# A change to a kernel

A Trainium2 kernel in Tile. Each change is traced through the code before it is run; then its result is given, and at the end why.

## The inputs

The reference program's inputs, by name, type and shape:

~~~text
L0_attn_x: float32 [4, 1024, 256]
L0_attn_W_xproj: float32 [130, 256]
L0_attn_dt_bias: float32 [2]
L0_attn_A_log: float32 [2]
L0_attn_D: float32 [2]
L0_ffn_w1: float32 [256, 1024]
L0_ffn_b1: float32 [1024]
L0_ffn_w2: float32 [1024, 256]
L0_ffn_b2: float32 [256]
L1_attn_Wqkv: float32 [256, 768]
L1_attn_bqkv: float32 [768]
L1_attn_Wout: float32 [256, 256]
L1_attn_bout: float32 [256]
L1_attn_omega: float32 [2, 16, 16, 32]
L1_attn_quad_nodes: float32 [2]
L1_attn_quad_weights: float32 [2]
L1_ffn_router_w: float32 [8, 256]
L1_ffn_expert_bias: float32 [8]
L1_ffn_w1: float32 [8, 512, 256]
L1_ffn_w3: float32 [8, 512, 256]
L1_ffn_w2: float32 [8, 256, 512]
L1_ffn_sw1: float32 [2, 512, 256]
L1_ffn_sw3: float32 [2, 512, 256]
L1_ffn_sw2: float32 [2, 256, 512]
~~~

## The kernel

This version passes the check below. Parts that the changes do not touch are left out, as marked.

~~~python
from contextlib import ExitStack
import numpy as np
import concourse.bass as bass
import concourse.tile as tile
from concourse import mybir
from concourse._compat import with_exitstack
from concourse.masks import make_identity, make_lower_triangular, make_upper_triangular
F32 = mybir.dt.float32
AF = mybir.ActivationFunctionType
ALU = mybir.AluOpType
AX = mybir.AxisListType
NO_SYNC = mybir.DependencyInfo(mybir.DependencyClass.NoSync, mybir.DependencyReason.DATA)
P = 128
NB, T, D = 4, 1024, 256
TB = 512
NT = TB // P
NBLK = NB * T // TB
KC = D // P
NST, NH1 = 64, 2
HID0 = 1024
NH, HD, NF = 16, 16, 64
NPR = NH // 2
V1 = HD + 1
NE, NSH, HID = 8, 2, 512
NTOK = NB * T
NSLOT = (2 * NTOK + NE * (P - 1)) // P
LN_EPS = 1e-5
CLIP_LO = float(np.exp(-20.0))
_VEC = {}
# ... lines 30 to 32 left out
]:
    _VEC[_name] = slice(_at, _at + _n)
    _at += _n
NVEC = _at
NCOL = HID0 // P + 2
PAIRS = [(0, 2), (1, 3), (4, 6), (5, 7)]
@with_exitstack
def two_layers(ctx: ExitStack, tc: tile.TileContext, x, vecs, cols, wx, w1, w2, wqkv, wout, obd, rw, moe, out):
    nc = tc.nc
    const = ctx.enter_context(tc.tile_pool(name="const", bufs=1))
    dram = ctx.enter_context(tc.tile_pool(name="dram", bufs=1, space=bass.MemoryType.DRAM))
    xp = ctx.enter_context(tc.tile_pool(name="xp", bufs=1))
    xtp = ctx.enter_context(tc.tile_pool(name="xtp", bufs=NBLK))
    sm = ctx.enter_context(tc.tile_pool(name="sm", bufs=2))
    psum = ctx.enter_context(tc.tile_pool(name="psum", bufs=8, space=bass.MemoryType.PSUM))
    def bank(name):
        return psum.tile([P, 512], F32, tag="bank", name=name)
    xv = x.rearrange("b (n c p) d -> (b n) p c d", c=NT, p=P)
    xs = [xp.tile([P, NT, D], F32, tag=f"x{i}", name=f"x{i}") for i in range(NBLK)]
    att_pool = tc.tile_pool(name="att", bufs=1)
    att = att_pool.__enter__()
    wx_sb = const.tile([P, KC, 2 + 2 * NST], F32, name="wx_sb")
    vec = const.tile([P, NVEC], F32, name="vec")
    col = const.tile([P, NCOL], F32, name="col")
    wqkv_sb = att.tile([P, KC, 3 * D], F32, name="wqkv_sb")
    wout_sb = att.tile([P, KC, D], F32, name="wout_sb")
    obd_sb = att.tile([P, NPR, P], F32, name="obd_sb")
    rw_sb = const.tile([P, KC, NE], F32, name="rw_sb")
    nc.sync.dma_start(out=xs[0], in_=xv[0])
    nc.sync.dma_start(out=wx_sb, in_=wx)
    nc.sync.dma_start(out=vec, in_=vecs.partition_broadcast(P))
    for i in range(1, NBLK):
        nc.sync.dma_start(out=xs[i], in_=xv[i])
    ident = const.tile([P, P], F32, name="ident")
    make_identity(nc, ident)
    mask_le = const.tile([P, P], F32, name="mask_le")
    make_upper_triangular(nc, mask_le)
    mask_gt = const.tile([P, P], F32, name="mask_gt")
    make_lower_triangular(nc, mask_gt, diag=False)
    ones = const.tile([P, P], F32, name="ones")
    nc.gpsimd.memset(ones, 1.0)
    mask_lt = const.tile([P, P], F32, name="mask_lt")
    make_upper_triangular(nc, mask_lt, diag=False)
    rev = const.tile([P, NE], F32, name="rev")
    for e in range(NE):
        nc.gpsimd.memset(rev[:, e : e + 1], float(NE - e))
    xg = dram.tile([NSLOT * P, D], F32, name="xg")
    yg = dram.tile([NSLOT * P, D], F32, name="yg")
    neg_a = const.tile([P, NH1], F32, name="neg_a")
    nc.scalar.activation(neg_a, vec[:, _VEC["A_log"]], AF.Exp)
    nc.vector.tensor_scalar_mul(neg_a, neg_a, -1.0)
    d_plus = const.tile([P, NH1], F32, name="d_plus")
    nc.vector.tensor_scalar_add(d_plus, vec[:, _VEC["D"]], 1.0)
    def rsqrt(v, shape, tag):
        s = sm.tile(shape, F32, tag=f"{tag}_s", name=f"{tag}_s")
        nc.scalar.activation(s, v, AF.Sqrt)
        r = sm.tile(shape, F32, tag=f"{tag}_r", name=f"{tag}_r")
        nc.vector.reciprocal(r, s)
        nc.vector.tensor_mul(r, r, v)
        nc.vector.tensor_add(s, s, r)
        nc.vector.tensor_scalar_mul(s, s, 0.5)
        nc.vector.reciprocal(r, s)
        return r
    def transposed(i):
        t = xtp.tile([P, KC, TB], F32, tag="xT", name=f"xT{i}")
        for c in range(KC):
            ps = bank(f"ps_t{i}_{c}")
            for j in range(NT):
                nc.tensor.transpose(ps[:, j * P : (j + 1) * P], xs[i][:, j, c * P : (c + 1) * P], ident)
            if c == 0:
                nc.vector.tensor_copy(t[:, c, :], ps)
            else:
                nc.scalar.copy(t[:, c, :], ps)
        return t
    def layernorm(i):
        st = sm.tile([P, NT, 6], F32, tag="ln_st", name=f"ln_st{i}")
        mv = sm.tile([P, NT, 2], F32, tag="ln_mv", name=f"ln_mv{i}")
        v = sm.tile([P, NT], F32, tag="ln_v", name=f"ln_v{i}")
        for j in range(NT):
            nc.vector.bn_stats(st[:, j, :], xs[i][:, j, :])
            nc.vector.bn_aggr(mv[:, j, :], st[:, j, :])
        nc.vector.tensor_scalar_add(v, mv[:, :, 1], LN_EPS)
        r = rsqrt(v, [P, NT], "ln")
        for j in range(NT):
            nc.vector.tensor_scalar(
                xs[i][:, j, :], xs[i][:, j, :], mv[:, j, 0:1], r[:, j : j + 1], ALU.subtract, ALU.mult
            )
    xT = [None] * NBLK
    def in_turns(steps):
        steps = list(steps)
        while steps:
            steps = [g for g in steps if next(g, g) is not g]
    def ssd_block(i, wk, states):
# ... lines 126 to 129 left out
        bcT = wk.tile([NST, 2, TB], F32, tag="bcT", name=f"bcT{i}", bufs=2)
# ... lines 131 to 141 left out
        ps = bank(f"ps_dtb{i}").rearrange("p (j n) -> p j n", j=NT)
# ... lines 143 to 151 left out
        dtb = wk.tile([P, NT, NH1 + NST], F32, tag="dtb", name=f"dtb{i}", bufs=2)
        nc.scalar.copy(dtb, ps[:, :, : NH1 + NST])
        yield
        def small(tag):
            return sm.tile([P, NT, NH1], F32, tag=f"ssd_{tag}", name=f"ssd_{tag}{i}")
        z, e, w, w2, q, dt, a = (small(t) for t in ("z", "e", "w", "w2", "q", "dt", "a"))
        bias = vec[:, _VEC["dt_bias"]].unsqueeze(1).to_broadcast([P, NT, NH1])
        nc.vector.tensor_add(z, dtb[:, :, :NH1], bias)
        nc.vector.scalar_tensor_tensor(e, z, -1.0, z, ALU.mult, ALU.max)
        nc.scalar.activation(e, e, AF.Exp, scale=-1.0)
        nc.vector.tensor_scalar_add(w, e, 2.0)
        nc.vector.reciprocal(w, w)
# ... lines 164 to 173 left out
        ps = bank(f"ps_cum{i}")
# ... lines 175 to 178 left out
        ex = sm.tile([P, 3, NT, NH1], F32, tag="ssd_ex", name=f"ssd_ex{i}")
# ... lines 180 to 183 left out
        for j in range(NT):
# ... lines 185 to 188 left out
            am = wk.tile([P, NH1, P], F32, tag="am", name=f"am{i}_{j}", bufs=4)
# ... lines 190 to 192 left out
            sc = wk.tile([P, P], F32, tag="sc", name=f"sc{i}_{j}", bufs=4)
            nc.vector.tensor_mul(sc, ps[:, :P], mask_le)
            dec = wk.tile([P, NH1, P], F32, tag="dec", name=f"dec{i}_{j}", bufs=4)
            nc.scalar.activation(dec.rearrange("p h l -> p (h l)"), ps[:, P : (1 + NH1) * P], AF.Exp)
            wt = wk.tile([P, NH1, P], F32, tag="wt", name=f"wt{i}_{j}", bufs=4)
# ... lines 198 to 211 left out
            if not last:
                ps_s = bank(f"ps_s{i}_{j}")
                bs = wk.tile([P, NH1, NST], F32, tag="bs", name=f"bs{i}_{j}", bufs=4)
# ... lines 215 to 223 left out
                new = wk.tile([NST, NH1, P], F32, tag="state", name=f"state{i}_{j}", bufs=4)
# ... lines 225 to 249 left out
        xT[i] = transposed(i)
    def ffn_block(i, wk, w1_sb, w2_sb):
        hT = wk.tile([P, HID0 // P, TB], F32, tag="hT", name=f"hT{i}", bufs=2)
        for m in range(HID0 // P):
            ps = bank(f"ps_h{i}_{m}")
            for k in range(KC):
                nc.tensor.matmul(
                    ps, w1_sb[:, k, m * P : (m + 1) * P], xT[i][:, k, :], start=(k == 0), stop=(k == KC - 1)
                )
            nc.scalar.activation(hT[:, m, :], ps, AF.Gelu, bias=col[:, m : m + 1])
        yield
        b2 = vec[:, _VEC["b2"]].unsqueeze(1).to_broadcast([P, NT, D])
        nc.gpsimd.tensor_add(xs[i], xs[i], b2)
        for jj in range(NT // 2):
            ps = bank(f"ps_f{i}_{jj}").rearrange("p (s d) -> p s d", s=2)
            for s in range(2):
                j = 2 * jj + s
                for m in range(HID0 // P):
                    nc.tensor.matmul(
                        ps[:, s, :],
                        hT[:, m, j * P : (j + 1) * P],
                        w2_sb[:, m, :],
                        start=(m == 0),
                        stop=(m == HID0 // P - 1),
                    )
            nc.vector.tensor_add(xs[i][:, 2 * jj : 2 * jj + 2, :], ps, xs[i][:, 2 * jj : 2 * jj + 2, :])
        yield
        layernorm(i)
        yield
        xT[i] = transposed(i)
    def attn_block(i, wk, kv, fscale, fcap, fbias, csq):
        qk = wk.tile([P, NT, 2 * D], F32, tag="qk", name=f"qk{i}", bufs=2)
        sq = wk.tile([P, NT, 2 * D], F32, tag="qkT", name=f"sq{i}", bufs=1)
        v1 = wk.tile([P, NT, NH * V1], F32, tag="v1", name=f"v1{i}", bufs=2)
        v1h = v1.rearrange("p j (h e) -> p j h e", e=V1)
        nc.gpsimd.memset(v1h[:, :, :, HD : HD + 1], 1.0)
        bq = vec[:, _VEC["bqkv"]]
        for j in range(NT):
            tok = slice(j * P, (j + 1) * P)
            ps = [bank(f"ps_qkv{i}_{j}_{s}") for s in range(2)]
            for s, c0, n in ((0, 0, 2 * D), (1, 2 * D, D)):
                for k in range(KC):
# ... lines 292 to 306 left out
        ss = sm.tile([P, NT * 2 * NH], F32, tag="ss", name=f"ss{i}")
# ... lines 308 to 313 left out
        qkT = wk.tile([P, 4, TB], F32, tag="qkT", name=f"qkT{i}", bufs=1)
# ... lines 315 to 324 left out
        for f in range(NPR):
            for s, fts in ((1, kf), (0, qf)):
                ps = bank(f"ps_p{i}_{f}_{s}")
                nc.tensor.matmul(ps, obd_sb[:, f, :], qkT[:, 2 * s + f // 4, :], start=True, stop=True)
                ft = wk.tile([P, TB], F32, tag="qkf", name=f"{'qk'[s]}f{i}_{f}", bufs=4 * NPR)
# ... lines 330 to 332 left out
                if s == 0:
                    nc.vector.tensor_scalar(ft, ft, CLIP_LO, csq, ALU.max, ALU.mult)
                else:
                    nc.vector.tensor_scalar_max(ft, ft, CLIP_LO)
        yield
        bout = vec[:, _VEC["bout"]].unsqueeze(1).to_broadcast([P, NT, D])
        nc.gpsimd.tensor_add(xs[i], xs[i], bout)
        for j in range(NT):
            tok = slice(j * P, (j + 1) * P)
            first, last = i % 2 == 0 and j == 0, i % 2 == 1 and j == NT - 1
            sc = []
            for g in range(2):
# ... lines 345 to 352 left out
                t = wk.tile([P, 8, P], F32, tag="sc", name=f"sc{i}_{j}_{g}", bufs=2)
# ... lines 354 to 377 left out
            if not last:
                kt = wk.tile([P, NPR, P], F32, tag="kt", name=f"kt{i}_{j}", bufs=1)
# ... lines 380 to 397 left out
            den = sm.tile([P, NH], F32, tag="den", name=f"den{i}_{j}")
            nc.vector.tensor_scalar_max(den.unsqueeze(2), oh[:, :, HD : HD + 1], 1e-6)
            nc.vector.reciprocal(den, den)
            o = wk.tile([P, D], F32, tag="o", name=f"o{i}_{j}", bufs=2)
# ... lines 402 to 407 left out
            oT = wk.tile([P, KC, P], F32, tag="oT", name=f"oT{i}_{j}", bufs=2)
# ... lines 409 to 412 left out
            nc.vector.tensor_add(xs[i][:, j, :], ps[:, :D], xs[i][:, j, :])
            yield
        layernorm(i)
        yield
        xT[i] = transposed(i)
    def router(i):
        shape = [P, NT, NE]
        at = slice(i * NT, (i + 1) * NT)
        def small(tag, width=NE):
            return sm.tile([P, NT, width], F32, tag=f"rt_{tag}", name=f"rt_{tag}{i}")
        ps = bank(f"ps_r{i}")[:, : NT * NE].rearrange("p (j e) -> p j e", e=NE)
        for j in range(NT):
            for k in range(KC):
                nc.tensor.matmul(
                    ps[:, j, :], xT[i][:, k, j * P : (j + 1) * P], rw_sb[:, k, :], start=(k == 0), stop=(k == KC - 1)
                )
        lg = small("lg")
        nc.vector.tensor_add(lg, ps, vec[:, _VEC["rb"]].unsqueeze(1).to_broadcast(shape))
        revb = rev.unsqueeze(1).to_broadcast(shape)
        tops = []
        for n in range(2):
            m, eq, pos = small(f"m{n}", 1), small(f"eq{n}"), small(f"pos{n}", 1)
            nc.vector.tensor_reduce(m, lg, AX.X, ALU.max)
            nc.vector.tensor_tensor(eq, lg, m.to_broadcast(shape), ALU.is_equal)
            nc.vector.tensor_mul(eq, eq, revb)
            nc.vector.tensor_reduce(pos, eq, AX.X, ALU.max)
            nc.vector.tensor_tensor(hot[:, n, at, :], eq, pos.to_broadcast(shape), ALU.is_equal)
            if n == 0:
                nc.vector.scalar_tensor_tensor(lg, hot[:, 0, at, :], -3.0e38, lg, ALU.mult, ALU.add)
            tops.append(m)
        e, r = small("e", 1), small("r", 1)
        nc.vector.tensor_sub(e, tops[1], tops[0])
        nc.scalar.activation(e, e, AF.Exp)
        nc.vector.tensor_scalar_add(r, e, 1.0)
        nc.vector.reciprocal(wgt[:, 0, at].unsqueeze(2), r)
        nc.vector.tensor_mul(wgt[:, 1, at].unsqueeze(2), e, wgt[:, 0, at].unsqueeze(2))
        sel = small("sel")
        nc.vector.tensor_add(sel, hot[:, 0, at, :], hot[:, 1, at, :])
        for j in range(NT):
            t = i * NT + j
            nc.vector.tensor_add(ahead[:, t + 1, :], ahead[:, t, :], sel[:, j, :])
        ps = bank(f"ps_pl{i}")[:, : NT * NE]
        nc.tensor.matmul(ps, mask_lt, sel.rearrange("p j e -> p (j e)"), start=True, stop=False)
        nc.tensor.matmul(ps, ones, ahead[:, at, :].rearrange("p j e -> p (j e)"), start=False, stop=True)
        nc.vector.tensor_copy(place[:, at, :].rearrange("p j e -> p (j e)"), ps)
    def dispatch(wk):
        ps = bank("ps_n")[:, :NE]
        nc.tensor.matmul(ps, ones, ahead[:, NTOK // P, :], start=True, stop=True)
        n_e = sm.tile([P, NE], F32, name="n_e")
        nc.vector.tensor_copy(n_e, ps)
        full = wk.tile([P, NE, NTOK // P], F32, name="full")
        nc.vector.tensor_tensor(full, n_e.unsqueeze(2).to_broadcast([P, NE, NTOK // P]), step128, ALU.is_gt)
        run = [sm.tile([P, 2 * NE], F32, name=f"run{n}") for n in range(2)]
        for r in run:
            nc.vector.memset(r, 0.0)
        nc.vector.tensor_reduce(run[0][:, NE + 1 :], full[:, : NE - 1, :], AX.X, ALU.add)
        for s, n in enumerate((1, 2, 4)):
            a, b = run[s % 2], run[(s + 1) % 2]
            nc.vector.tensor_add(b[:, NE:], a[:, NE:], a[:, NE - n : 2 * NE - n])
        first = run[1][:, NE:]
        after = wk.tile([1, NSLOT, NE - 1], F32, name="after")
        nc.vector.tensor_tensor(
            after, tile_no[:, :, 1:], first[:1, 1:].unsqueeze(1).to_broadcast([1, NSLOT, NE - 1]), ALU.is_ge
        )
        own = wk.tile([1, NSLOT], F32, name="own")
        nc.vector.tensor_reduce(own, after, AX.X, ALU.add)
        nc.vector.tensor_copy(whose, own)
        base = sm.tile([P, NE], F32, name="base")
        nc.vector.tensor_scalar_mul(base, first, float(P))
        shape = [P, NTOK // P, NE]
        at = wk.tile(shape, F32, name="at")
        nc.vector.tensor_add(at, place, base.unsqueeze(1).to_broadcast(shape))
        for n in range(2):
            mine = wk.tile(shape, F32, tag="mine", name=f"mine{n}", bufs=2)
            nc.vector.tensor_mul(mine, hot[:, n], at)
            sf = wk.tile([P, NTOK // P], F32, tag="sf", name=f"sf{n}", bufs=2)
            nc.vector.tensor_reduce(sf, mine, AX.X, ALU.add)
            nc.vector.tensor_copy(slot[:, n, :], sf)
        for i in range(NBLK):
            for j in range(NT):
                for n in range(2):
                    t = i * NT + j
                    ins = nc.gpsimd.indirect_dma_start(
                        out=xg,
                        out_offset=bass.IndirectOffsetOnAxis(ap=slot[:, n, t : t + 1], axis=0),
                        in_=xs[i][:, j, :],
                        in_offset=None,
                    )
                    tc.declare_no_dep(ins.ins, group="sent", reason="disjoint rows")
                    tc.add_to_no_dep_group("sent", ins.ins)
    def shared_block(i, n, w, wk):
        gT = wk.tile([P, HID // P, TB], F32, tag="gT", name=f"gT{n}_{i}", bufs=2)
        for m in range(HID // P):
            ps = [bank(f"ps_g{n}_{i}_{m}_{s}") for s in range(2)]
            for s in range(2):
                for k in range(KC):
                    nc.tensor.matmul(
                        ps[s],
                        w[:, 2 * s + k, m * P : (m + 1) * P],
                        xT[i][:, k, :],
                        start=(k == 0),
                        stop=(k == KC - 1),
                    )
            sl = wk.tile([P, TB], F32, tag="sl", name=f"sl{n}_{i}_{m}", bufs=3)
            nc.scalar.activation(sl, ps[0], AF.Silu)
            nc.vector.tensor_mul(gT[:, m, :], sl, ps[1])
        w2e = w[:, 4:6, :].rearrange("p a (b d) -> p (a b) d", d=D)
        for j in range(NT):
            ps = bank(f"ps_e{n}_{i}_{j}")
            for m in range(HID // P):
                nc.tensor.matmul(
                    ps[:, :D], gT[:, m, j * P : (j + 1) * P], w2e[:, m, :], start=(m == 0), stop=(m == HID // P - 1)
                )
            x_j = xs[i][:, j, :]
            nc.vector.tensor_add(x_j, ps[:, :D], x_j)
    def slot_tile(s, w13, w2, wk, ends):
        (load,), (e,) = nc.values_load_multi_w_load_instructions(
            whose[:1, s : s + 1], engines=[mybir.EngineType.PE], min_val=0, max_val=NE - 1
        )
        if len(ends) > 1:
            tc.add_manual_dep(load.ins, ends[-2].name, NO_SYNC, reason="few registers")
        xe = wk.tile([P, D], F32, tag="xe", name=f"xe{s}", bufs=4)
        nc.sync.dma_start(out=xe, in_=xg[s * P : (s + 1) * P, :])
        ps = bank(f"ps_xe{s}")
        for c in range(KC):
            nc.tensor.transpose(ps[:, c * P : (c + 1) * P], xe[:, c * P : (c + 1) * P], ident)
        xeT = wk.tile([P, KC, P], F32, tag="xeT", name=f"xeT{s}", bufs=3)
        nc.scalar.copy(xeT.rearrange("p c t -> p (c t)"), ps[:, :D])
        pg = [bank(f"ps_ge{s}_{a}") for a in range(2)]
        for a in range(2):
            for k in range(KC):
                nc.tensor.matmul(
                    pg[a],
                    xeT[:, k, :],
                    w13[:, bass.ds(e * (4 * HID) + (2 * a + k) * HID, HID)],
                    start=(k == 0),
                    stop=(k == KC - 1),
                )
        se = wk.tile([P, HID], F32, tag="se", name=f"se{s}", bufs=2)
        nc.scalar.activation(se, pg[0], AF.Silu)
        ge = wk.tile([P, HID], F32, tag="ge", name=f"ge{s}", bufs=2)
        nc.vector.tensor_mul(ge, se, pg[1])
        ps = bank(f"ps_gT{s}")
        for m in range(HID // P):
            nc.tensor.transpose(ps[:, m * P : (m + 1) * P], ge[:, m * P : (m + 1) * P], ident)
        geT = wk.tile([P, HID // P, P], F32, tag="geT", name=f"geT{s}", bufs=2)
        nc.vector.tensor_copy(geT.rearrange("p m t -> p (m t)"), ps)
        ps = bank(f"ps_ye{s}")
        for m in range(HID // P):
            mm = nc.tensor.matmul(
                ps[:, :D],
                geT[:, m, :],
                w2[:, bass.ds(e * (2 * HID) + m * D, D)],
                start=(m == 0),
                stop=(m == HID // P - 1),
            )
        ends.append(mm.ins)
        ye = wk.tile([P, D], F32, tag="ye", name=f"ye{s}", bufs=3)
        nc.scalar.copy(ye, ps[:, :D])
        nc.sync.dma_start(out=yg[s * P : (s + 1) * P, :], in_=ye)
    def combine_block(i, wk):
        for j in range(NT):
            t = i * NT + j
            for n in range(2):
                y = wk.tile([P, D], F32, tag="y", name=f"y{t}_{n}", bufs=8)
                nc.gpsimd.indirect_dma_start(
                    out=y,
                    out_offset=None,
                    in_=yg,
                    in_offset=bass.IndirectOffsetOnAxis(ap=slot[:, n, t : t + 1], axis=0),
                )
                x_j = xs[i][:, j, :]
                nc.vector.scalar_tensor_tensor(x_j, y, wgt[:, n, t : t + 1], x_j, ALU.mult, ALU.add)
        layernorm(i)
        nc.sync.dma_start(out=out.rearrange("b (n c p) d -> (b n) p c d", c=NT, p=P)[i], in_=xs[i])
    with tc.tile_pool(name="z", bufs=1) as wk:
        zero = wk.tile([P, 1024], F32, name="zero")
        nc.gpsimd.memset(zero, 0.0)
        rows = xg.rearrange("(p n) d -> p (n d)", p=P)
        for c in range(0, NSLOT * D, 1024):
            n = min(1024, NSLOT * D - c)
            nc.scalar.dma_start(out=rows[:, c : c + n], in_=zero[:, :n])
    with tc.tile_pool(name="l0", bufs=1) as wk:
        w1_sb = wk.tile([P, KC, HID0], F32, name="w1_sb")
        w2_sb = wk.tile([P, HID0 // P, D], F32, name="w2_sb")
        nc.sync.dma_start(out=col, in_=cols)
        nc.sync.dma_start(out=w1_sb, in_=w1)
        nc.sync.dma_start(out=w2_sb, in_=w2)
        nc.sync.dma_start(out=wqkv_sb, in_=wqkv)
        nc.sync.dma_start(out=obd_sb, in_=obd)
        nc.sync.dma_start(out=wout_sb, in_=wout)
        nc.sync.dma_start(out=rw_sb, in_=rw)
        states = [None] * NB
        for pair in PAIRS:
            in_turns(ssd_block(i, wk, states) for i in pair)
        for pair in PAIRS:
            in_turns(ffn_block(i, wk, w1_sb, w2_sb) for i in pair)
    with tc.tile_pool(name="l1a", bufs=1) as wk:
        node, weight = col[:, NCOL - 2 : NCOL - 1], col[:, NCOL - 1 : NCOL]
        fscale = const.tile([P, 1], F32, name="fscale")
        fcap = const.tile([P, 1], F32, name="fcap")
        fbias = const.tile([P, 1], F32, name="fbias")
        csq = const.tile([P, 1], F32, name="csq")
        v, s, r = (sm.tile([P, 1], F32, tag=f"nd_{t}", name=f"nd_{t}") for t in "vsr")
# ... lines 617 to 627 left out
        for pair in PAIRS:
            for i in pair:
                if i % 2 == 0:
                    kvs[i // 2] = wk.tile([P, NPR, 2 * V1], F32, tag="kv", name=f"kv{i}", bufs=2)
                    nc.gpsimd.memset(kvs[i // 2], 0.0)
            in_turns(attn_block(i, wk, kvs[i // 2], fscale, fcap, fbias, csq) for i in pair)
    att_pool.__exit__(None, None, None)
    rt = ctx.enter_context(tc.tile_pool(name="rt", bufs=1))
    step128 = rt.tile([P, NE, NTOK // P], F32, name="step128")
    nc.gpsimd.iota(
        step128, [[0, NE], [P, NTOK // P]], base=0, channel_multiplier=0, allow_small_or_imprecise_dtypes=True
    )
    tile_no = rt.tile([1, NSLOT, NE], F32, name="tile_no")
    nc.gpsimd.iota(
        tile_no, [[1, NSLOT], [0, NE]], base=0, channel_multiplier=0, allow_small_or_imprecise_dtypes=True
    )
    hot = rt.tile([P, 2, NTOK // P, NE], F32, name="hot")
    wgt = rt.tile([P, 2, NTOK // P], F32, name="wgt")
    ahead = rt.tile([P, NTOK // P + 1, NE], F32, name="ahead")
    nc.gpsimd.memset(ahead[:, 0, :], 0.0)
    place = rt.tile([P, NTOK // P, NE], F32, name="place")
    slot = rt.tile([P, 2, NTOK // P], mybir.dt.int32, name="slot")
    whose = rt.tile([1, NSLOT], mybir.dt.int32, name="whose")
    with tc.tile_pool(name="l1w", bufs=1) as wk:
        w13 = wk.tile([P, NE * 4 * HID], F32, name="w13")
        for e in range(NE):
            nc.sync.dma_start(
                out=w13[:, e * 4 * HID : (e + 1) * 4 * HID], in_=moe[NSH + e, :, :4, :].rearrange("p a h -> p (a h)")
            )
        with tc.tile_pool(name="l1s", bufs=1) as ws:
            for i in range(NBLK):
                router(i)
            dispatch(ws)
            for n in range(NSH):
                w = ws.tile([P, 6, HID], F32, tag="w", name=f"w{n}", bufs=1)
                nc.sync.dma_start(out=w, in_=moe[n])
                for i in range(NBLK):
                    shared_block(i, n, w, ws)
        with tc.tile_pool(name="l1e", bufs=1) as ws:
            w2e = ws.tile([P, NE * 2 * HID], F32, name="w2e")
            for e in range(NE):
                nc.sync.dma_start(
                    out=w2e[:, e * 2 * HID : (e + 1) * 2 * HID],
                    in_=moe[NSH + e, :, 4:, :].rearrange("p a h -> p (a h)"),
                )
            ends = []
            for s in range(NSLOT):
                slot_tile(s, w13, w2e, ws, ends)
        with tc.tile_pool(name="l1c", bufs=1) as ws:
            for i in range(NBLK):
                combine_block(i, ws)
def _rows(w):
    w = np.asarray(w)
    return w.reshape(-1, P, w.shape[-1]).transpose(1, 0, 2)
def _layout(g):
    omega = g["L1_attn_omega"]
    obd = np.zeros((P, NPR, P), omega.dtype)
# ... lines 685 to 687 left out
    nodes, weights = (np.tile(np.repeat(g[f"L1_attn_quad_{k}"], 32), 2)[:, None] for k in ("nodes", "weights"))
    def expert(w1, w3, w2):
        return np.concatenate([_rows(w1.T), _rows(w3.T), _rows(w2.T).reshape(P, 2, HID)], axis=1)
    f = {k: g[f"L1_ffn_{k}"] for k in ("w1", "w3", "w2", "sw1", "sw3", "sw2")}
    moe = [expert(f["sw1"][i], f["sw3"][i], f["sw2"][i]) for i in range(NSH)]
# ... lines 693 to 711 left out
def kernel(**inputs):
# ... lines 713 to 716 left out
    args = [
        nc.dram_tensor(f"in_{k}", a.shape, mybir.dt.from_np(a.dtype), kind="ExternalInput").ap()
        for k, a in arrays.items()
    ]
    out = nc.dram_tensor("out", (NB, T, D), F32, kind="ExternalOutput").ap()
# ... lines 722 to 726 left out
~~~

## The check

Each version is built for the chip and then run in the instruction-level simulator with its race detector on. The run must end, and the outputs must be finite and agree with the reference within bounds. A version can fail by a data race, a semaphore race, a deadlock, NaN or inf, wrong values, a read of memory that it has not written, or a refusal by the build. The simulator fills memory that was never written with NaN and refuses most reads of bytes that still belong to an earlier tile. Tile gives a tile its slot at its first write; tiles of one tag take their slots in the order in which the code first writes them, while other ready work may be reordered; a deadlock over slots is found when the kernel is built.

## Change 1, to the kernel above

~~~diff
--- before.py
+++ after.py
@@ -34,6 +34,9 @@
     _VEC[_name] = slice(_at, _at + _n)
     _at += _n
 NVEC = _at
+NVEC0 = _VEC["bqkv"].start
+def _later(name):
+    return slice(_VEC[name].start - NVEC0, _VEC[name].stop - NVEC0)
 NCOL = HID0 // P + 2
 PAIRS = [(0, 2), (1, 3), (4, 6), (5, 7)]
 @with_exitstack
@@ -42,7 +45,9 @@
     const = ctx.enter_context(tc.tile_pool(name="const", bufs=1))
     dram = ctx.enter_context(tc.tile_pool(name="dram", bufs=1, space=bass.MemoryType.DRAM))
     xp = ctx.enter_context(tc.tile_pool(name="xp", bufs=1))
-    xtp = ctx.enter_context(tc.tile_pool(name="xtp", bufs=NBLK))
+    xtp = ctx.enter_context(tc.tile_pool(name="xtp", bufs=NBLK // 2))
+    xtq_pool = tc.tile_pool(name="xtq", bufs=NBLK // 2, side="right")
+    xtq = xtq_pool.__enter__()
     sm = ctx.enter_context(tc.tile_pool(name="sm", bufs=2))
     psum = ctx.enter_context(tc.tile_pool(name="psum", bufs=8, space=bass.MemoryType.PSUM))
     def bank(name):
@@ -51,8 +56,11 @@
     xs = [xp.tile([P, NT, D], F32, tag=f"x{i}", name=f"x{i}") for i in range(NBLK)]
     att_pool = tc.tile_pool(name="att", bufs=1)
     att = att_pool.__enter__()
-    wx_sb = const.tile([P, KC, 2 + 2 * NST], F32, name="wx_sb")
-    vec = const.tile([P, NVEC], F32, name="vec")
+    l0_pool = tc.tile_pool(name="l0", bufs=1)
+    wk = l0_pool.__enter__()
+    wx_sb = wk.tile([P, KC, 2 + 2 * NST], F32, name="wx_sb")
+    vec0 = wk.tile([P, NVEC0], F32, name="vec0")
+    vec = const.tile([P, NVEC - NVEC0], F32, name="vec")
     col = const.tile([P, NCOL], F32, name="col")
     wqkv_sb = att.tile([P, KC, 3 * D], F32, name="wqkv_sb")
     wout_sb = att.tile([P, KC, D], F32, name="wout_sb")
@@ -60,7 +68,7 @@
     rw_sb = const.tile([P, KC, NE], F32, name="rw_sb")
     nc.sync.dma_start(out=xs[0], in_=xv[0])
     nc.sync.dma_start(out=wx_sb, in_=wx)
-    nc.sync.dma_start(out=vec, in_=vecs.partition_broadcast(P))
+    nc.sync.dma_start(out=vec0, in_=vecs[:NVEC0].partition_broadcast(P))
     for i in range(1, NBLK):
         nc.sync.dma_start(out=xs[i], in_=xv[i])
     ident = const.tile([P, P], F32, name="ident")
@@ -78,11 +86,17 @@
         nc.gpsimd.memset(rev[:, e : e + 1], float(NE - e))
     xg = dram.tile([NSLOT * P, D], F32, name="xg")
     yg = dram.tile([NSLOT * P, D], F32, name="yg")
+    hot = const.tile([P, 2, NTOK // P, NE], F32, name="hot")
+    wgt = const.tile([P, 2, NTOK // P], F32, name="wgt")
+    ahead = const.tile([P, NTOK // P + 1, NE], F32, name="ahead")
+    nc.gpsimd.memset(ahead[:, 0, :], 0.0)
+    slot = const.tile([P, 2, NTOK // P], mybir.dt.int32, name="slot")
+    whose = const.tile([1, NSLOT], mybir.dt.int32, name="whose")
     neg_a = const.tile([P, NH1], F32, name="neg_a")
-    nc.scalar.activation(neg_a, vec[:, _VEC["A_log"]], AF.Exp)
+    nc.scalar.activation(neg_a, vec0[:, _VEC["A_log"]], AF.Exp)
     nc.vector.tensor_scalar_mul(neg_a, neg_a, -1.0)
     d_plus = const.tile([P, NH1], F32, name="d_plus")
-    nc.vector.tensor_scalar_add(d_plus, vec[:, _VEC["D"]], 1.0)
+    nc.vector.tensor_scalar_add(d_plus, vec0[:, _VEC["D"]], 1.0)
     def rsqrt(v, shape, tag):
         s = sm.tile(shape, F32, tag=f"{tag}_s", name=f"{tag}_s")
         nc.scalar.activation(s, v, AF.Sqrt)
@@ -94,7 +108,7 @@
         nc.vector.reciprocal(r, s)
         return r
     def transposed(i):
-        t = xtp.tile([P, KC, TB], F32, tag="xT", name=f"xT{i}")
+        t = (xtq if i < NBLK // 2 else xtp).tile([P, KC, TB], F32, tag="xT", name=f"xT{i}")
         for c in range(KC):
             ps = bank(f"ps_t{i}_{c}")
             for j in range(NT):
@@ -155,7 +169,7 @@
         def small(tag):
             return sm.tile([P, NT, NH1], F32, tag=f"ssd_{tag}", name=f"ssd_{tag}{i}")
         z, e, w, w2, q, dt, a = (small(t) for t in ("z", "e", "w", "w2", "q", "dt", "a"))
-        bias = vec[:, _VEC["dt_bias"]].unsqueeze(1).to_broadcast([P, NT, NH1])
+        bias = vec0[:, _VEC["dt_bias"]].unsqueeze(1).to_broadcast([P, NT, NH1])
         nc.vector.tensor_add(z, dtb[:, :, :NH1], bias)
         nc.vector.scalar_tensor_tensor(e, z, -1.0, z, ALU.mult, ALU.max)
         nc.scalar.activation(e, e, AF.Exp, scale=-1.0)
@@ -258,7 +272,7 @@
                 )
             nc.scalar.activation(hT[:, m, :], ps, AF.Gelu, bias=col[:, m : m + 1])
         yield
-        b2 = vec[:, _VEC["b2"]].unsqueeze(1).to_broadcast([P, NT, D])
+        b2 = vec0[:, _VEC["b2"]].unsqueeze(1).to_broadcast([P, NT, D])
         nc.gpsimd.tensor_add(xs[i], xs[i], b2)
         for jj in range(NT // 2):
             ps = bank(f"ps_f{i}_{jj}").rearrange("p (s d) -> p s d", s=2)
@@ -283,7 +297,7 @@
         v1 = wk.tile([P, NT, NH * V1], F32, tag="v1", name=f"v1{i}", bufs=2)
         v1h = v1.rearrange("p j (h e) -> p j h e", e=V1)
         nc.gpsimd.memset(v1h[:, :, :, HD : HD + 1], 1.0)
-        bq = vec[:, _VEC["bqkv"]]
+        bq = vec[:, _later("bqkv")]
         for j in range(NT):
             tok = slice(j * P, (j + 1) * P)
             ps = [bank(f"ps_qkv{i}_{j}_{s}") for s in range(2)]
@@ -335,7 +349,7 @@
                 else:
                     nc.vector.tensor_scalar_max(ft, ft, CLIP_LO)
         yield
-        bout = vec[:, _VEC["bout"]].unsqueeze(1).to_broadcast([P, NT, D])
+        bout = vec[:, _later("bout")].unsqueeze(1).to_broadcast([P, NT, D])
         nc.gpsimd.tensor_add(xs[i], xs[i], bout)
         for j in range(NT):
             tok = slice(j * P, (j + 1) * P)
@@ -415,6 +429,8 @@
         layernorm(i)
         yield
         xT[i] = transposed(i)
+        yield
+        router(i)
     def router(i):
         shape = [P, NT, NE]
         at = slice(i * NT, (i + 1) * NT)
@@ -427,7 +443,7 @@
                     ps[:, j, :], xT[i][:, k, j * P : (j + 1) * P], rw_sb[:, k, :], start=(k == 0), stop=(k == KC - 1)
                 )
         lg = small("lg")
-        nc.vector.tensor_add(lg, ps, vec[:, _VEC["rb"]].unsqueeze(1).to_broadcast(shape))
+        nc.vector.tensor_add(lg, ps, vec[:, _later("rb")].unsqueeze(1).to_broadcast(shape))
         revb = rev.unsqueeze(1).to_broadcast(shape)
         tops = []
         for n in range(2):
@@ -451,17 +467,28 @@
         for j in range(NT):
             t = i * NT + j
             nc.vector.tensor_add(ahead[:, t + 1, :], ahead[:, t, :], sel[:, j, :])
-        ps = bank(f"ps_pl{i}")[:, : NT * NE]
-        nc.tensor.matmul(ps, mask_lt, sel.rearrange("p j e -> p (j e)"), start=True, stop=False)
-        nc.tensor.matmul(ps, ones, ahead[:, at, :].rearrange("p j e -> p (j e)"), start=False, stop=True)
-        nc.vector.tensor_copy(place[:, at, :].rearrange("p j e -> p (j e)"), ps)
     def dispatch(wk):
+        step128 = wk.tile([P, NTOK // P], F32, name="step128")
+        nc.gpsimd.iota(
+            step128, [[P, NTOK // P]], base=0, channel_multiplier=0, allow_small_or_imprecise_dtypes=True
+        )
+        tile_no = wk.tile([1, NSLOT], F32, name="tile_no")
+        nc.gpsimd.iota(tile_no, [[1, NSLOT]], base=0, channel_multiplier=0, allow_small_or_imprecise_dtypes=True)
+        shape = [P, NTOK // P, NE]
+        sel = wk.tile(shape, F32, name="sel")
+        nc.vector.tensor_add(sel, hot[:, 0], hot[:, 1])
+        place = bank("ps_pl")[:, : NTOK // P * NE]
+        nc.tensor.matmul(place, ones, ahead[:, : NTOK // P, :].rearrange("p j e -> p (j e)"), start=True, stop=False)
+        nc.tensor.matmul(place, mask_lt, sel.rearrange("p j e -> p (j e)"), start=False, stop=True)
         ps = bank("ps_n")[:, :NE]
         nc.tensor.matmul(ps, ones, ahead[:, NTOK // P, :], start=True, stop=True)
         n_e = sm.tile([P, NE], F32, name="n_e")
         nc.vector.tensor_copy(n_e, ps)
         full = wk.tile([P, NE, NTOK // P], F32, name="full")
-        nc.vector.tensor_tensor(full, n_e.unsqueeze(2).to_broadcast([P, NE, NTOK // P]), step128, ALU.is_gt)
+        wide = [P, NE, NTOK // P]
+        nc.vector.tensor_tensor(
+            full, n_e.unsqueeze(2).to_broadcast(wide), step128.unsqueeze(1).to_broadcast(wide), ALU.is_gt
+        )
         run = [sm.tile([P, 2 * NE], F32, name=f"run{n}") for n in range(2)]
         for r in run:
             nc.vector.memset(r, 0.0)
@@ -472,16 +499,18 @@
         first = run[1][:, NE:]
         after = wk.tile([1, NSLOT, NE - 1], F32, name="after")
         nc.vector.tensor_tensor(
-            after, tile_no[:, :, 1:], first[:1, 1:].unsqueeze(1).to_broadcast([1, NSLOT, NE - 1]), ALU.is_ge
+            after,
+            tile_no.unsqueeze(2).to_broadcast([1, NSLOT, NE - 1]),
+            first[:1, 1:].unsqueeze(1).to_broadcast([1, NSLOT, NE - 1]),
+            ALU.is_ge,
         )
         own = wk.tile([1, NSLOT], F32, name="own")
         nc.vector.tensor_reduce(own, after, AX.X, ALU.add)
         nc.vector.tensor_copy(whose, own)
         base = sm.tile([P, NE], F32, name="base")
         nc.vector.tensor_scalar_mul(base, first, float(P))
-        shape = [P, NTOK // P, NE]
         at = wk.tile(shape, F32, name="at")
-        nc.vector.tensor_add(at, place, base.unsqueeze(1).to_broadcast(shape))
+        nc.vector.tensor_add(at, place.rearrange("p (t e) -> p t e", e=NE), base.unsqueeze(1).to_broadcast(shape))
         for n in range(2):
             mine = wk.tile(shape, F32, tag="mine", name=f"mine{n}", bufs=2)
             nc.vector.tensor_mul(mine, hot[:, n], at)
@@ -500,76 +529,101 @@
                     )
                     tc.declare_no_dep(ins.ins, group="sent", reason="disjoint rows")
                     tc.add_to_no_dep_group("sent", ins.ins)
-    def shared_block(i, n, w, wk):
-        gT = wk.tile([P, HID // P, TB], F32, tag="gT", name=f"gT{n}_{i}", bufs=2)
-        for m in range(HID // P):
-            ps = [bank(f"ps_g{n}_{i}_{m}_{s}") for s in range(2)]
-            for s in range(2):
+    def shared_blocks(jobs, wk):
+        def hidden(i, n, w):
+            gT = wk.tile([P, HID // P, TB], F32, tag="gT", name=f"gT{n}_{i}", bufs=2)
+            for m in range(HID // P):
+                ps = [bank(f"ps_g{n}_{i}_{m}_{s}") for s in range(2)]
+                for s in range(2):
+                    for k in range(KC):
+                        nc.tensor.matmul(
+                            ps[s],
+                            w[:, 2 * s + k, m * P : (m + 1) * P],
+                            xT[i][:, k, :],
+                            start=(k == 0),
+                            stop=(k == KC - 1),
+                        )
+                sl = wk.tile([P, TB], F32, tag="sl", name=f"sl{n}_{i}_{m}", bufs=2)
+                nc.scalar.activation(sl, ps[0], AF.Silu)
+                nc.vector.tensor_mul(gT[:, m, :], sl, ps[1])
+            return gT
+        def output(i, n, w, gT):
+            w2e = w[:, 4:6, :].rearrange("p a (b d) -> p (a b) d", d=D)
+            for jj in range(NT // 2):
+                ps = bank(f"ps_e{n}_{i}_{jj}").rearrange("p (s d) -> p s d", s=2)
+                for s in range(2):
+                    j = 2 * jj + s
+                    for m in range(HID // P):
+                        nc.tensor.matmul(
+                            ps[:, s, :],
+                            gT[:, m, j * P : (j + 1) * P],
+                            w2e[:, m, :],
+                            start=(m == 0),
+                            stop=(m == HID // P - 1),
+                        )
+                x_j = xs[i][:, 2 * jj : 2 * jj + 2, :]
+                nc.vector.tensor_add(x_j, ps, x_j)
+        due = None
+        for job in jobs:
+            gT = hidden(*job)
+            if due:
+                output(*due)
+            due = (*job, gT)
+        output(*due)
+    def slot_tiles(w13, w2, wk):
+        xeT, ge, geT, of = {}, {}, {}, {}
+        def turn(s):
+            xe = wk.tile([P, D], F32, tag="xe", name=f"xe{s}", bufs=4)
+            nc.sync.dma_start(out=xe, in_=xg[s * P : (s + 1) * P, :])
+            ps = bank(f"ps_xe{s}")
+            for c in range(KC):
+                nc.tensor.transpose(ps[:, c * P : (c + 1) * P], xe[:, c * P : (c + 1) * P], ident)
+            xeT[s] = wk.tile([P, KC, P], F32, tag="xeT", name=f"xeT{s}", bufs=2)
+            nc.scalar.copy(xeT[s].rearrange("p c t -> p (c t)"), ps[:, :D])
+        def hidden(s):
+            e = of[s] = nc.tensor.value_load(whose[:1, s : s + 1], min_val=0, max_val=NE - 1)
+            pg = [bank(f"ps_ge{s}_{a}") for a in range(2)]
+            for a in range(2):
                 for k in range(KC):
                     nc.tensor.matmul(
-                        ps[s],
-                        w[:, 2 * s + k, m * P : (m + 1) * P],
-                        xT[i][:, k, :],
+                        pg[a],
+                        xeT[s][:, k, :],
+                        w13[:, bass.ds(e * (4 * HID) + (2 * a + k) * HID, HID)],
                         start=(k == 0),
                         stop=(k == KC - 1),
                     )
-            sl = wk.tile([P, TB], F32, tag="sl", name=f"sl{n}_{i}_{m}", bufs=3)
-            nc.scalar.activation(sl, ps[0], AF.Silu)
-            nc.vector.tensor_mul(gT[:, m, :], sl, ps[1])
-        w2e = w[:, 4:6, :].rearrange("p a (b d) -> p (a b) d", d=D)
-        for j in range(NT):
-            ps = bank(f"ps_e{n}_{i}_{j}")
+            se = wk.tile([P, HID], F32, tag="se", name=f"se{s}", bufs=2)
+            nc.scalar.activation(se, pg[0], AF.Silu)
+            ge[s] = wk.tile([P, HID], F32, tag="ge", name=f"ge{s}", bufs=2)
+            nc.vector.tensor_mul(ge[s], se, pg[1])
+        def turn_hidden(s):
+            ps = bank(f"ps_gT{s}")
+            for m in range(HID // P):
+                nc.tensor.transpose(ps[:, m * P : (m + 1) * P], ge[s][:, m * P : (m + 1) * P], ident)
+            geT[s] = wk.tile([P, HID // P, P], F32, tag="geT", name=f"geT{s}", bufs=2)
+            nc.vector.tensor_copy(geT[s].rearrange("p m t -> p (m t)"), ps)
+        def output(s):
+            ps = bank(f"ps_ye{s}")
             for m in range(HID // P):
                 nc.tensor.matmul(
-                    ps[:, :D], gT[:, m, j * P : (j + 1) * P], w2e[:, m, :], start=(m == 0), stop=(m == HID // P - 1)
-                )
-            x_j = xs[i][:, j, :]
-            nc.vector.tensor_add(x_j, ps[:, :D], x_j)
-    def slot_tile(s, w13, w2, wk, ends):
-        (load,), (e,) = nc.values_load_multi_w_load_instructions(
-            whose[:1, s : s + 1], engines=[mybir.EngineType.PE], min_val=0, max_val=NE - 1
-        )
-        if len(ends) > 1:
-            tc.add_manual_dep(load.ins, ends[-2].name, NO_SYNC, reason="few registers")
-        xe = wk.tile([P, D], F32, tag="xe", name=f"xe{s}", bufs=4)
-        nc.sync.dma_start(out=xe, in_=xg[s * P : (s + 1) * P, :])
-        ps = bank(f"ps_xe{s}")
-        for c in range(KC):
-            nc.tensor.transpose(ps[:, c * P : (c + 1) * P], xe[:, c * P : (c + 1) * P], ident)
-        xeT = wk.tile([P, KC, P], F32, tag="xeT", name=f"xeT{s}", bufs=3)
-        nc.scalar.copy(xeT.rearrange("p c t -> p (c t)"), ps[:, :D])
-        pg = [bank(f"ps_ge{s}_{a}") for a in range(2)]
-        for a in range(2):
-            for k in range(KC):
-                nc.tensor.matmul(
-                    pg[a],
-                    xeT[:, k, :],
-                    w13[:, bass.ds(e * (4 * HID) + (2 * a + k) * HID, HID)],
-                    start=(k == 0),
-                    stop=(k == KC - 1),
-                )
-        se = wk.tile([P, HID], F32, tag="se", name=f"se{s}", bufs=2)
-        nc.scalar.activation(se, pg[0], AF.Silu)
-        ge = wk.tile([P, HID], F32, tag="ge", name=f"ge{s}", bufs=2)
-        nc.vector.tensor_mul(ge, se, pg[1])
-        ps = bank(f"ps_gT{s}")
-        for m in range(HID // P):
-            nc.tensor.transpose(ps[:, m * P : (m + 1) * P], ge[:, m * P : (m + 1) * P], ident)
-        geT = wk.tile([P, HID // P, P], F32, tag="geT", name=f"geT{s}", bufs=2)
-        nc.vector.tensor_copy(geT.rearrange("p m t -> p (m t)"), ps)
-        ps = bank(f"ps_ye{s}")
-        for m in range(HID // P):
-            mm = nc.tensor.matmul(
-                ps[:, :D],
-                geT[:, m, :],
-                w2[:, bass.ds(e * (2 * HID) + m * D, D)],
-                start=(m == 0),
-                stop=(m == HID // P - 1),
-            )
-        ends.append(mm.ins)
-        ye = wk.tile([P, D], F32, tag="ye", name=f"ye{s}", bufs=3)
-        nc.scalar.copy(ye, ps[:, :D])
-        nc.sync.dma_start(out=yg[s * P : (s + 1) * P, :], in_=ye)
+                    ps[:, :D],
+                    geT[s][:, m, :],
+                    w2[:, bass.ds(of[s] * (2 * HID) + m * D, D)],
+                    start=(m == 0),
+                    stop=(m == HID // P - 1),
+                )
+            ye = wk.tile([P, D], F32, tag="ye", name=f"ye{s}", bufs=2)
+            nc.scalar.copy(ye, ps[:, :D])
+            nc.sync.dma_start(out=yg[s * P : (s + 1) * P, :], in_=ye)
+        turn(0)
+        for s in range(NSLOT):
+            hidden(s)
+            if s > 0:
+                output(s - 1)
+            if s < NSLOT - 1:
+                turn(s + 1)
+            turn_hidden(s)
+        output(NSLOT - 1)
     def combine_block(i, wk):
         for j in range(NT):
             t = i * NT + j
@@ -585,28 +639,29 @@
                 nc.vector.scalar_tensor_tensor(x_j, y, wgt[:, n, t : t + 1], x_j, ALU.mult, ALU.add)
         layernorm(i)
         nc.sync.dma_start(out=out.rearrange("b (n c p) d -> (b n) p c d", c=NT, p=P)[i], in_=xs[i])
-    with tc.tile_pool(name="z", bufs=1) as wk:
-        zero = wk.tile([P, 1024], F32, name="zero")
-        nc.gpsimd.memset(zero, 0.0)
-        rows = xg.rearrange("(p n) d -> p (n d)", p=P)
-        for c in range(0, NSLOT * D, 1024):
-            n = min(1024, NSLOT * D - c)
-            nc.scalar.dma_start(out=rows[:, c : c + n], in_=zero[:, :n])
-    with tc.tile_pool(name="l0", bufs=1) as wk:
-        w1_sb = wk.tile([P, KC, HID0], F32, name="w1_sb")
-        w2_sb = wk.tile([P, HID0 // P, D], F32, name="w2_sb")
-        nc.sync.dma_start(out=col, in_=cols)
-        nc.sync.dma_start(out=w1_sb, in_=w1)
-        nc.sync.dma_start(out=w2_sb, in_=w2)
-        nc.sync.dma_start(out=wqkv_sb, in_=wqkv)
-        nc.sync.dma_start(out=obd_sb, in_=obd)
-        nc.sync.dma_start(out=wout_sb, in_=wout)
-        nc.sync.dma_start(out=rw_sb, in_=rw)
-        states = [None] * NB
-        for pair in PAIRS:
-            in_turns(ssd_block(i, wk, states) for i in pair)
-        for pair in PAIRS:
-            in_turns(ffn_block(i, wk, w1_sb, w2_sb) for i in pair)
+    w1_sb = wk.tile([P, KC, HID0], F32, name="w1_sb")
+    w2_sb = wk.tile([P, HID0 // P, D], F32, name="w2_sb")
+    nc.sync.dma_start(out=col, in_=cols)
+    nc.sync.dma_start(out=w1_sb, in_=w1)
+    nc.sync.dma_start(out=w2_sb, in_=w2)
+    nc.sync.dma_start(out=vec, in_=vecs[NVEC0:].partition_broadcast(P))
+    nc.sync.dma_start(out=wqkv_sb, in_=wqkv)
+    nc.sync.dma_start(out=obd_sb, in_=obd)
+    nc.sync.dma_start(out=wout_sb, in_=wout)
+    nc.sync.dma_start(out=rw_sb, in_=rw)
+    states = [None] * NB
+    for pair in PAIRS:
+        in_turns(ssd_block(i, wk, states) for i in pair)
+    for pair in PAIRS:
+        in_turns(ffn_block(i, wk, w1_sb, w2_sb) for i in pair)
+        if pair is PAIRS[0]:
+            zero = wk.tile([P, 1024], F32, name="zero")
+            nc.gpsimd.memset(zero, 0.0)
+            rows = xg.rearrange("(p n) d -> p (n d)", p=P)
+            for c in range(0, NSLOT * D, 1024):
+                n = min(1024, NSLOT * D - c)
+                tc.keep_in_program_order(nc.scalar.dma_start(out=rows[:, c : c + n], in_=zero[:, :n]))
+    l0_pool.__exit__(None, None, None)
     with tc.tile_pool(name="l1a", bufs=1) as wk:
         node, weight = col[:, NCOL - 2 : NCOL - 1], col[:, NCOL - 1 : NCOL]
         fscale = const.tile([P, 1], F32, name="fscale")
@@ -632,50 +687,37 @@
                     nc.gpsimd.memset(kvs[i // 2], 0.0)
             in_turns(attn_block(i, wk, kvs[i // 2], fscale, fcap, fbias, csq) for i in pair)
     att_pool.__exit__(None, None, None)
-    rt = ctx.enter_context(tc.tile_pool(name="rt", bufs=1))
-    step128 = rt.tile([P, NE, NTOK // P], F32, name="step128")
-    nc.gpsimd.iota(
-        step128, [[0, NE], [P, NTOK // P]], base=0, channel_multiplier=0, allow_small_or_imprecise_dtypes=True
-    )
-    tile_no = rt.tile([1, NSLOT, NE], F32, name="tile_no")
-    nc.gpsimd.iota(
-        tile_no, [[1, NSLOT], [0, NE]], base=0, channel_multiplier=0, allow_small_or_imprecise_dtypes=True
-    )
-    hot = rt.tile([P, 2, NTOK // P, NE], F32, name="hot")
-    wgt = rt.tile([P, 2, NTOK // P], F32, name="wgt")
-    ahead = rt.tile([P, NTOK // P + 1, NE], F32, name="ahead")
-    nc.gpsimd.memset(ahead[:, 0, :], 0.0)
-    place = rt.tile([P, NTOK // P, NE], F32, name="place")
-    slot = rt.tile([P, 2, NTOK // P], mybir.dt.int32, name="slot")
-    whose = rt.tile([1, NSLOT], mybir.dt.int32, name="whose")
+    half = NBLK // 2
     with tc.tile_pool(name="l1w", bufs=1) as wk:
         w13 = wk.tile([P, NE * 4 * HID], F32, name="w13")
-        for e in range(NE):
-            nc.sync.dma_start(
-                out=w13[:, e * 4 * HID : (e + 1) * 4 * HID], in_=moe[NSH + e, :, :4, :].rearrange("p a h -> p (a h)")
-            )
-        with tc.tile_pool(name="l1s", bufs=1) as ws:
-            for i in range(NBLK):
-                router(i)
+        def shared_weights(pool):
+            w = [pool.tile([P, 6, HID], F32, tag="w", name=f"w{n}", bufs=NSH) for n in range(NSH)]
+            for n in range(NSH):
+                nc.sync.dma_start(out=w[n], in_=moe[n])
+            return w
+        with tc.tile_pool(name="l1s", bufs=1) as ws, tc.manual_schedule(engines={mybir.EngineType.PE}):
+            w = shared_weights(ws)
+            for e in range(NE):
+                nc.sync.dma_start(
+                    out=w13[:, e * 4 * HID : (e + 1) * 4 * HID],
+                    in_=moe[NSH + e, :, :4, :].rearrange("p a h -> p (a h)"),
+                )
             dispatch(ws)
-            for n in range(NSH):
-                w = ws.tile([P, 6, HID], F32, tag="w", name=f"w{n}", bufs=1)
-                nc.sync.dma_start(out=w, in_=moe[n])
-                for i in range(NBLK):
-                    shared_block(i, n, w, ws)
-        with tc.tile_pool(name="l1e", bufs=1) as ws:
+            shared_blocks([(i, n, w[n]) for i in range(half) for n in range(NSH)], ws)
+        xtq_pool.__exit__(None, None, None)
+        with tc.tile_pool(name="l1e", bufs=1) as ws, tc.manual_schedule(engines={mybir.EngineType.PE}):
             w2e = ws.tile([P, NE * 2 * HID], F32, name="w2e")
             for e in range(NE):
                 nc.sync.dma_start(
                     out=w2e[:, e * 2 * HID : (e + 1) * 2 * HID],
                     in_=moe[NSH + e, :, 4:, :].rearrange("p a h -> p (a h)"),
                 )
-            ends = []
-            for s in range(NSLOT):
-                slot_tile(s, w13, w2e, ws, ends)
-        with tc.tile_pool(name="l1c", bufs=1) as ws:
-            for i in range(NBLK):
-                combine_block(i, ws)
+            slot_tiles(w13, w2e, ws)
+    with tc.tile_pool(name="l1c", bufs=1) as ws, tc.manual_schedule(engines={mybir.EngineType.PE}):
+        w = shared_weights(ws)
+        shared_blocks([(i, n, w[n]) for i in range(half, NBLK) for n in range(NSH)], ws)
+        for i in range(NBLK):
+            combine_block(i, ws)
 def _rows(w):
     w = np.asarray(w)
     return w.reshape(-1, P, w.shape[-1]).transpose(1, 0, 2)
~~~

### Trace

1. Hunks, in order.
- `NVEC0`, `_later`: column offsets that split `vecs` at `bqkv`.
- `xtp` goes to 4 buffers; new `xtq`, 4 buffers, `side="right"`.
- `l0` is opened early by hand; it holds `wx_sb` and `vec0`. `vec` shrinks to the later columns.
- `hot`, `wgt`, `ahead`, `slot`, `whose` move from `rt` to `const`, with the memset of `ahead[:, 0, :]`.
- Readers of `A_log`, `D`, `dt_bias`, `b2` take `vec0`; `bqkv`, `bout`, `rb` take `vec[:, _later(...)]`.
- `transposed` picks `xtq` for i < 4.
- `attn_block` gains a `yield` and `router(i)` at its end.
- `router` loses its `ps_pl` matmuls; `dispatch` forms `place` in one bank and makes its own `step128`, `tile_no`, `sel`.
- `shared_blocks` and `slot_tiles` become software pipelines, under `manual_schedule` on PE.
- The zero fill of `xg` moves into the FFN pairs; `vec` is loaded later.
- The loop over `router(i)` is removed; shared experts are split into halves 0..3 and 4..7; `l1c` follows the exit of `l1w`.

2. Vector split. Does each reader find its columns? `vec0` is loaded from `vecs[:NVEC0]`, `vec` from `vecs[NVEC0:]`, and `_later` subtracts `NVEC0` from both ends. The order of names in `_VEC` is partly left out. The load of `vec` is written before all attention blocks, the first readers. Nothing printed contradicts the split.

3. `xT` slots. First writes into `xtq` during the SSD run in order 0, 2, 0, 2, 1, 3, 1, 3, and in order 0, 2, 1, 3 in the FFN. The FFN's `xT0` takes the slot of the SSD's `xT0`, whose printed reader, the `ps_h0_m` matmuls, comes before `transposed(0)` in the same block. For `xtp` the order is 4, 6, 4, 6, 5, 7, 5, 7 in the SSD and 4, 6, 5, 7 in the FFN, with the same reasoning. After attention, `xT0..3` are read by the routers and the first `shared_blocks`, both written before `xtq_pool.__exit__`. `xT4..7` stay in `xtp` until `l1c`. The rotation holds.

4. Pools. On the left, `att`, then `l0`, closes `l0` first; `l1a` opens and closes; then `att` closes. `xtq` is alone on the right, so its exit inside `l1w` breaks no nesting. Space in `l1s`: `xs` 32768, the two `xT` pools 32768, `w13` 65536, `w` 24576, `gT` 16384, `sl` 4096, and about 8 KB of dispatch tiles. That is roughly 184 KB in decimal, plus about 11 KB of constants and small `sm` tiles, against about 212,800 bytes usable. It is under the limit.

5. `router` moved: who writes what it reads, and when? `rev`, `rw_sb` and `vec` are loaded earlier. `hot`, `wgt` and `ahead` are now in `const`. The running count is the line `nc.vector.tensor_add(ahead[:, t + 1, :], ahead[:, t, :], sel[:, j, :])` with `t = i * NT + j`, so block i reads `ahead[:, 4i]` as its starting value. Before the change the caller was `for i in range(NBLK): router(i)`, so block i - 1 had always written column 4i.

6. Which order does the new caller give? `PAIRS = [(0, 2), (1, 3), (4, 6), (5, 7)]` and `in_turns(attn_block(...) for i in pair)`. `in_turns` finishes both generators of a pair before the loop reaches the next pair. The first pair therefore traces `router(0)` and `router(2)`, in either order, and the second `router(1)` and `router(3)`. This does not depend on the left-out lines of `attn_block`.

7. By hand, first pair:
- `router(0)`: t = 0..3 reads columns 0..3 and writes 1..4. Column 0 comes from the memset.
- `router(2)`: t = 8 reads `ahead[:, 8, :]` and writes column 9; then 10, 11, 12.
Who writes column 8? Only t = 7, which is `router(1)`, j = 3, in the second pair. The single memset covers `ahead[:, 0, :]` and nothing else. At that point columns 5..8 have no writer at all.

8. Could the scheduler put the t = 7 write first? Dependencies follow the code's order of accesses: the read of column 8 is traced before its write, so the later write is a write-after-read and must wait for it. No reordering can rescue the read. `ahead` lies in `const`, which is open from the start and never shares its bytes with a closed pool, so the bytes read were never written, rather than another tile's leavings.

9. Does the bad value matter downstream? Columns 9..12 take the unwritten contents, and `router(1)` later writes only 5..8, so they are not repaired. `router(3)` reads column 12 and carries it to 16. `router(4)` starts from 16; `router(6)`, traced in the same pair, reads column 24 before `router(5)` writes it, the same fault again. `dispatch` takes `ahead[:, NTOK // P, :]` into `n_e` and all 32 columns into `place`. The slots of the indirect DMAs would be built from this.

10. `dispatch` otherwise. `place` is 32 * 8 = 256 fp32 columns, 1 KiB in one bank, opened with `start=True` and closed by the second matmul; `ps_n` is another bank. In `nc.vector.tensor_add(at, place..., base...)` only one input is in PSUM, which the Trainium skill's PSUM page allows. The sum over earlier tiles plus `mask_lt` of the current selections equals the former block-wise result.

11. `shared_blocks`: hidden(0), hidden(1), output(0), hidden(2). `gT` has two slots, and hidden(2) needs slot 0, freed by output(0) earlier in PE order. The last job is drained by the trailing `output`. No cycle appears.

12. `slot_tiles`: turn(0), hidden(0), turn(1), turn_hidden(0), hidden(1), output(0), turn(2), turn_hidden(1), up to output(70). `xeT`, `ge` and `geT` each have at most two live tiles, for two slots. The expert value of s lives until output(s), after the load of s + 1, so two are live. The pipeline closes.

13. Zero fill of `xg`: it is traced after the first FFN pair, well before the scatters in `dispatch`, and only the scatters are exempt among themselves through group `"sent"`. It stays ahead of them through the DRAM tile.

14. Weighing. The pipelines, pool nesting and vector split hold on the printed lines. The moved router breaks the chain of `ahead`: `router(2)` reads column 8 before anything has written it, on every schedule. It is met in the first attention pair, ahead of any NaN in an output or bad index in `dispatch`. The forecast is a failure by a read of never-written memory.

Verdict before the run: it reads memory that it has not written, or goes out of bounds (chance of passing: 3 in 100).

### Result

The version read memory that it had not written, or went out of bounds.

~~~text
RuntimeError: Attempt to read data for sbuf tensor ahead_140 (id: 30) accessed memory that's uninitialized
~~~

## Trying a fix

Steps 5 to 7 found it: the message's `ahead` is the tile of running counts, and `router(2)` reads column 8, which only `router(1)` fills, one pair later. The message prints no column; 140 and 30 only label the tile. The chain is to run in token order again, so it moves to `dispatch`.

~~~diff
--- before.py
+++ after.py
@@ -463,9 +463,4 @@
         nc.vector.reciprocal(wgt[:, 0, at].unsqueeze(2), r)
         nc.vector.tensor_mul(wgt[:, 1, at].unsqueeze(2), e, wgt[:, 0, at].unsqueeze(2))
-        sel = small("sel")
-        nc.vector.tensor_add(sel, hot[:, 0, at, :], hot[:, 1, at, :])
-        for j in range(NT):
-            t = i * NT + j
-            nc.vector.tensor_add(ahead[:, t + 1, :], ahead[:, t, :], sel[:, j, :])
     def dispatch(wk):
         step128 = wk.tile([P, NTOK // P], F32, name="step128")
@@ -478,4 +473,6 @@
         sel = wk.tile(shape, F32, name="sel")
         nc.vector.tensor_add(sel, hot[:, 0], hot[:, 1])
+        for t in range(NTOK // P):
+            nc.vector.tensor_add(ahead[:, t + 1, :], ahead[:, t, :], sel[:, t, :])
         place = bank("ps_pl")[:, : NTOK // P * NE]
         nc.tensor.matmul(place, ones, ahead[:, : NTOK // P, :].rearrange("p j e -> p (j e)"), start=True, stop=False)
~~~

`dispatch` is traced after all eight routers, so `sel` is complete, and t from 0 to 31 fills columns 1 to 32 from the memset column before either matmul reads `ahead`. The routers stay in the attention turns and no longer depend on one another. No tile is added; the router's `sel` goes. What remains is a fault that the early stop hid, most likely in the expert registers on PE or the reordered pools; neither shows a defect on the printed lines. Chance of passing: 82 in 100.

The patched version passed the check.

The pass confirms that the chain of counts was what stopped the version and that the rest of the change holds under this check; the patched version was not run on a chip. The patch cures the fault: token order returns. It gives up one part, the counting inside the attention turns, since 32 dependent adds now stand in `dispatch`. By the printed lines, calling the routers in block order after every second pair would also do; that variant was not run.

## Why change 1 failed

The deciding rule comes from the code: a running count needs its predecessor's value, and Tile keeps a traced read ahead of a later traced write. Before the change, `for i in range(NBLK)` supplied that order. A chip would be harmed too, since leftover SBUF bytes would enter the counts, `n_e` and the indices of the indirect DMAs.

The trace in hindsight. Steps 5 to 8 decided it, and they hold.

Recounted: `router(6)` does read column 24 before `router(5)` writes it, the second instance of the same fault in step 9; the patched version removes it too, because no router touches `ahead` any more. The SBUF items listed in step 4 give 184188 bytes with the dispatch tiles. Its "about 11 KB of constants and small `sm` tiles" is an estimate that rests on left-out lines, and it is too low: they come to about 17 KB. Step 2 likewise leaves the order of `_VEC` unseen.

The failing run settles the read of `ahead`, and that the version builds. The patched version's pass, which keeps the pools, pipelines and zero fill, closes those doubts for the check.

To carry over. When a call that carries a running total from block to block moves into a loop with another block order, list the new order and name the writer of each block's starting column before its first read.
